# A change to a kernel

A Trainium2 kernel in Tile for eight cores. Each change is traced through the code before it is run; then its result is given, and at the end why.

## The inputs

From the reference program:

~~~python
kernel_name = 'mk_prb_d1_jaxref_r4_f2f730'
~~~

The reference program's inputs, by name, type and shape, before any split over the cores:

~~~text
L0_attn_x: bfloat16 [16, 512, 256]
L0_attn_Wq: bfloat16 [256, 256]
L0_attn_Wk: bfloat16 [256, 256]
L0_attn_Wv: bfloat16 [256, 256]
L0_attn_Wo: bfloat16 [256, 256]
L0_ffn_router_w: bfloat16 [32, 256]
L0_ffn_router_bias: bfloat16 [32]
L0_ffn_gate_w: bfloat16 [32, 128, 256]
L0_ffn_up_w: bfloat16 [32, 128, 256]
L0_ffn_down_w: bfloat16 [32, 256, 128]
L0_ffn_sgate_w: bfloat16 [512, 256]
L0_ffn_sup_w: bfloat16 [512, 256]
L0_ffn_sdown_w: bfloat16 [256, 512]
~~~

## The kernel

This version passes the check below.

~~~python
import math
from contextlib import ExitStack
from concourse import mybir, bass
from concourse.libnrt import ArmIdentity, get_dma_mask_from_physical
BF = mybir.dt.bfloat16
F32 = mybir.dt.float32
I32 = mybir.dt.int32
U32 = mybir.dt.uint32
U16 = mybir.dt.uint16
F16 = mybir.dt.float16
A = mybir.ActivationFunctionType
OP = mybir.AluOpType
AX = mybir.AxisListType
GRP = [list(range(8))]
def input_shard_spec():
    return {"L0_attn_x": (("core_a", "core_b", "hbm"), None, None)}
def kernel(tc, ins, outs):
    nc = tc.nc
    out = outs[0]
    x_d = ins["L0_attn_x"][:, :, :].rearrange("b t d -> (b t) d")
    w_d = {k: ins["L0_" + k] for k in ("attn_Wq", "attn_Wk", "attn_Wv", "attn_Wo", "ffn_router_w", "ffn_router_bias",
                                       "ffn_gate_w", "ffn_up_w", "ffn_down_w", "ffn_sgate_w", "ffn_sup_w", "ffn_sdown_w")}
    with tc.sbuf_pool(name="c", bufs=1) as cp, tc.sbuf_pool(name="w", bufs=2) as wp:
        xt = cp.tile([128, 8, 256], BF, name="xt")
        for b in range(2):
            nc.sync.dma_start(out=xt[:, 4 * b:4 * b + 4, :], in_=x_d[512 * b:512 * b + 512, :].rearrange("(j p) d -> p j d", p=128))
        def load_n(eng, name, src, c, tag=None):
            t = (wp.tile([128, c, src.shape[1]], BF, name=name, tag=tag, bufs=12) if tag else
                 cp.tile([128, c, src.shape[1]], BF, name=name))
            eng.dma_start(out=t[:], in_=src.rearrange("(c p) d -> p c d", p=128))
            return t
        rw = cp.tile([32, 256], BF, name="rw")
        nc.sync.dma_start(out=rw[:], in_=w_d["ffn_router_w"][:, :])
        rb = cp.tile([128, 32], BF, name="rb")
        nc.sync.dma_start(out=rb[:], in_=w_d["ffn_router_bias"][:].partition_broadcast(128))
        wkN = load_n(nc.scalar, "wkN", w_d["attn_Wk"][:, :], 2)
        wqN = load_n(nc.scalar, "wqN", w_d["attn_Wq"][:, :], 2)
        wvN = load_n(nc.scalar, "wvN", w_d["attn_Wv"][:, :], 2)
        dum = cp.tile([128, 1], F32, name="dum")
        nc.vector.memset(dum[:], 0.0)
        nc.scalar.activation(dum[:], dum[:], A.Sin)
        xT = cp.tile([128, 2, 1024], BF, name="xT")
        for c in range(2):
            nc.sync.dma_start_transpose(out=xT[:, c, :], in_=x_d[:, c * 128:(c + 1) * 128])
        gT = cp.tile([128, 2, 4096], BF, name="gT")
        uT = cp.tile([128, 2, 4096], BF, name="uT")
        dT = cp.tile([128, 1, 8192], BF, name="dT")
        g_d = w_d["ffn_gate_w"][:, :, :].rearrange("e h d -> (e h) d")
        u_d = w_d["ffn_up_w"][:, :, :].rearrange("e h d -> (e h) d")
        d_d = w_d["ffn_down_w"][:, :, :].rearrange("e d h -> (e d) h")
        for o in range(4):
            for (t, src) in ((gT, g_d), (uT, u_d)):
                for c in range(2):
                    nc.sync.dma_start_transpose(out=t[:, c, 1024 * o:1024 * o + 1024], in_=src[1024 * o:1024 * o + 1024, c * 128:(c + 1) * 128])
            for c in range(2):
                r = 2048 * o + 1024 * c
                nc.sync.dma_start_transpose(out=dT[:, 0, r:r + 1024], in_=d_d[r:r + 1024, :])
        sgN = load_n(nc.sync, "sgN", w_d["ffn_sgate_w"][:, :], 4, "xg")
        suN = load_n(nc.sync, "suN", w_d["ffn_sup_w"][:, :], 4, "xg")
        sdN = load_n(nc.sync, "sdN", w_d["ffn_sdown_w"][:, :], 2, "xg")
        woN = load_n(nc.sync, "woN", w_d["attn_Wo"][:, :], 2)
        z = cp.tile([128, 128], BF, name="z")
        nc.vector.memset(z[:], 0.0)
        ident = cp.tile([128, 128], BF, name="ident")
        nc.gpsimd.affine_select(out=ident[:], in_=z[:], pattern=[[-1, 128]], compare_op=OP.not_equal, fill=1.0,
                                base=0, channel_multiplier=1)
        pi = cp.tile([128, 2], I32, name="pi")
        nc.gpsimd.iota(pi[:, 0:1], pattern=[[0, 1]], base=0, channel_multiplier=1)
        ti = wp.tile([128, 512], I32, name="ti", tag="y")
        nc.gpsimd.iota(ti[:], pattern=[[1, 512]], base=0, channel_multiplier=0)
        ones = cp.tile([128, 128], BF, name="ones")
        nc.vector.memset(ones[:], 1.0)
        cmask = cp.tile([128, 128], BF, name="cmask")
        nc.gpsimd.affine_select(out=cmask[:], in_=ones[:], pattern=[[1, 128]], compare_op=OP.is_ge, fill=0.0,
                                base=0, channel_multiplier=-1)
        onh = cp.tile([128, 128], F16, name="onh")
        nc.vector.memset(onh[:], 1.0)
        tri = cp.tile([128, 128], F16, name="tri")
        nc.gpsimd.affine_select(out=tri[:], in_=onh[:], pattern=[[1, 128]], compare_op=OP.is_gt, fill=0.0,
                                base=0, channel_multiplier=-1)
        pm = cp.tile([128, 2], I32, name="pm")
        nc.vector.tensor_scalar(out=pm[:, 0:1], in0=pi[:, 0:1], scalar1=7, scalar2=None, op0=OP.bitwise_and)
        nc.vector.tensor_scalar(out=pm[:, 1:2], in0=pi[:, 0:1], scalar1=16, scalar2=None, op0=OP.bitwise_and)
        pf = cp.tile([128, 4], F32, name="pf")
        nc.vector.tensor_scalar(out=pf[:, 0:1], in0=pm[:, 0:1], scalar1=-0.125, scalar2=None, op0=OP.mult)
        nc.vector.tensor_scalar(out=pf[:, 1:2], in0=pm[:, 1:2], scalar1=-0.25 / 16, scalar2=0.25,
                                op0=OP.mult, op1=OP.add)
        nc.vector.memset(pf[:, 2:3], 10000.0)
        ve = cp.tile([128, 8], F32, name="ve")
        mh = cp.tile([128, 4], F32, name="mh")
        nc.vector.memset(mh[:], -0.5)
        nc.gpsimd.tensor_tensor(out=pf[:, 3:4], in0=pf[:, 2:3], in1=pf[:, 0:1], op=OP.pow)
        nc.vector.tensor_scalar(out=pf[:, 3:4], in0=pf[:, 3:4], scalar1=1.0 / (2 * math.pi), scalar2=None, op0=OP.mult)
        ang = wp.tile([128, 512], F32, name="ang", tag="y")
        nc.vector.tensor_scalar(out=ang[:], in0=ti[:], scalar1=pf[:, 3:4], scalar2=pf[:, 1:2], op0=OP.mult, op1=OP.add)
        cs = cp.tile([128, 512], F32, name="cs")
        nc.vector.tensor_scalar(out=cs[:], in0=ang[:], scalar1=12582912.0, scalar2=None, op0=OP.add)
        const_last = nc.vector.scalar_tensor_tensor(out=ang[:], in0=cs[:], scalar=12582912.0, in1=ang[:], op0=OP.subtract, op1=OP.subtract)
        id2i = cp.tile([128, 16], I32, name="id2i")
        nc.gpsimd.iota(id2i[:], pattern=[[256, 4], [0, 4]], base=0, channel_multiplier=2)
        id2 = cp.tile([128, 16], F16, name="id2")
        nc.vector.tensor_copy(out=id2[:], in_=id2i[:])
        iorep = cp.tile([128, 128, 16], F16, name="iorep")
        m16a = cp.tile([128, 8], F16, name="m16a")
        m16 = cp.tile([128, 8], F16, name="m16")
        s16 = cp.tile([128, 8, 16], F16, name="s16")
        s16r = cp.tile([128, 16], F32, name="s16r")
        fold = cp.tile([128, 4, 2, 16], BF, name="fold")
        i4 = ident[:].rearrange("p (a b c) -> p a b c", a=4, b=2)
        foldm = fold[:].rearrange("p a b c -> p (a b c)")
        wqE = cp.tile([128, 2, 512], BF, name="wqE")
        wkE = cp.tile([128, 2, 512], BF, name="wkE")
        wvT = cp.tile([128, 2, 256], BF, name="wvT")
        woT = cp.tile([128, 2, 256], BF, name="woT")
        sgT = cp.tile([128, 2, 512], BF, name="sgT")
        suT = cp.tile([128, 2, 512], BF, name="suT")
        sdT = cp.tile([128, 4, 256], BF, name="sdT")
        rwT = cp.tile([128, 2, 32], BF, name="rwT")
        xn = cp.tile([128, 8, 256], BF, name="xn")
        xnT = cp.tile([128, 2, 512, 2], BF, name="xnT")
        vaug = cp.tile([128, 8, 16, 17], BF, name="vaug")
        res = xn
        acc = cp.tile([128, 8, 256], F32, name="acc")
        st = cp.tile([128, 8, 6], F32, name="st")
        mv = cp.tile([128, 8, 2], F32, name="mv")
        rstd = cp.tile([128, 8], F32, name="rstd")
        nmr = cp.tile([128, 8], F32, name="nmr")
        idx = cp.tile([128, 2, 32, 8], U16, name="idx")
        swr = cp.tile([128, 32], F32, name="swr")
        rbf = cp.tile([128, 32], F32, name="rbf")
        sli = cp.tile([128, 8, 4], I32, name="sli")
        dg = cp.tile([128, 8, 128, 4], BF, name="dg")
        RL = cp.tile([128, 2, 4, 4, 4], F32, name="RL")
        with tc.psum_pool(name="pS", bufs=2) as pS, tc.psum_pool(name="pY", bufs=1) as pY, tc.psum_pool(name="pO", bufs=1) as pO, \
                tc.tile_pool(name="dr", bufs=1, space=bass.MemoryType.DRAM) as dr, ExitStack() as stk:
            gu_cm = ExitStack()
            pM = gu_cm.enter_context(tc.psum_pool(name="pM", bufs=2))
            yd = [dr.tile([4096, 256], BF, name="yd%d" % b) for b in range(2)]
            dve_last = [None]
            rts = {}
            s4s = {}
            pool_last = [None]
            def layernorm(b):
                js = slice(4 * b, 4 * b + 4)
                for j in range(4 * b, 4 * b + 4):
                    nc.vector.bn_stats(out=st[:, j, :], in_=xt[:, j, :])
                    nc.vector.bn_aggr(out=mv[:, j, :], in_=st[:, j, :])
                nc.vector.tensor_scalar(out=ve[:, js], in0=mv[:, js, 1], scalar1=1e-5, scalar2=None, op0=OP.add)
                pool_last[0] = nc.gpsimd.tensor_tensor(out=rstd[:, js], in0=ve[:, js], in1=mh[:, 0:4], op=OP.pow)
                nc.vector.scalar_tensor_tensor(out=nmr[:, js], in0=mv[:, js, 0], scalar=-1.0, in1=rstd[:, js], op0=OP.mult, op1=OP.mult)
            def PP(b):
                return pY
            def TG(b):
                return "y"
            def normalize(b):
                for j in range(4 * b, 4 * b + 4):
                    (nc.gpsimd if b else nc.vector).tensor_scalar(out=xn[:, j, :], in0=xt[:, j, :], scalar1=rstd[:, j:j + 1], scalar2=nmr[:, j:j + 1],
                                            op0=OP.mult, op1=OP.add)
                for kt in range(2):
                    pt = (pY if b else pS).tile([128, 4, 128], BF, name="pt", tag="y" if b else "s")
                    for j in range(4):
                        nc.tensor.transpose(pt[:, j, :], xn[:, 4 * b + j, kt * 128:(kt + 1) * 128], ident[:])
                    if True:
                        nc.scalar.activation(xnT[:, b, :, kt], pt[:].rearrange("p j t -> p (j t)"), A.Copy)
            def load_router():
                pt = pY.tile([128, 2, 32], BF, name="ptr", tag="y")
                for kt in range(2):
                    nc.tensor.transpose(pt[:, kt, :], rw[:, kt * 128:(kt + 1) * 128], ident[0:32, 0:32])
                nc.vector.tensor_copy(out=rwT[:], in_=pt[:])
                ps = pY.tile([128, 32], F32, name="psr", tag="y")
                for kt in range(2):
                    nc.tensor.matmul(ps[:], lhsT=ones[:], rhs=rwT[:, kt, :], start=kt == 0, stop=kt == 1)
                nc.vector.tensor_copy(out=swr[:], in_=ps[:])
                nc.vector.tensor_copy(out=rbf[:], in_=rb[:])
            def wtrans(src, nr, nk, pool, tag):
                pt = pool.tile([128, nk, nr * 128], BF, name="ptw", tag=tag)
                for k in range(nk):
                    for r in range(nr):
                        nc.tensor.transpose(pt[:, k, r * 128:r * 128 + 128], src[:, r, k * 128:k * 128 + 128], ident[:])
                return pt
            def ext(src, dst):
                pt = wtrans(src, 2, 2, pS, "s")
                v = pt[:].rearrange("p k (h i) -> p (k h) i", h=16)
                d = dst[:].rearrange("p k (h i) -> p (k h) i", h=16)
                nc.scalar.activation(d[:, :, 0:16], v[:, :, :], A.Copy)
                nc.scalar.activation(d[:, :, 16:24], v[:, :, 8:16], A.Copy, scale=-1.0)
                nc.scalar.activation(d[:, :, 24:32], v[:, :, 0:8], A.Copy)
            def wcopy(src, dst, nr, nk, pool, tag):
                pt = wtrans(src, nr, nk, pool, tag)
                nc.scalar.activation(dst[:], pt[:], A.Copy)
            def route(b, mid=None):
                js = slice(4 * b, 4 * b + 4)
                def bj(t):
                    return t.unsqueeze(1).to_broadcast([128, 4, 32])
                def be(t):
                    return t.unsqueeze(2).to_broadcast([128, 4, 32])
                pr = PP(b).tile([128, 4, 32], F32, name="pr", tag=TG(b))
                for j in range(4):
                    for kt in range(2):
                        nc.tensor.matmul(pr[:, j, :], lhsT=xT[:, kt, (4 * b + j) * 128:(4 * b + j + 1) * 128], rhs=rwT[:, kt, :],
                                         start=kt == 0, stop=kt == 1)
                t1 = wp.tile([128, 4, 32], F32, name="t1")
                lg = wp.tile([128, 4, 32], F32, name="lg")
                nc.vector.tensor_tensor(out=t1[:], in0=bj(swr[:]), in1=be(nmr[:, js]), op=OP.mult)
                nc.vector.tensor_tensor(out=t1[:], in0=t1[:], in1=bj(rbf[:]), op=OP.add)
                nc.vector.tensor_tensor(out=lg[:], in0=pr[:], in1=be(rstd[:, js]), op=OP.mult)
                nc.vector.tensor_tensor(out=lg[:], in0=lg[:], in1=t1[:], op=OP.add)
                mx = wp.tile([128, 4], F32, name="mx")
                nc.vector.tensor_reduce(out=mx[:], in_=lg[:], axis=AX.X, op=OP.max)
                lgl = nc.vector.tensor_tensor(out=lg[:], in0=lg[:], in1=be(mx[:]), op=OP.subtract)
                ex = wp.tile([128, 4, 32], F32, name="ex")
                nc.scalar.activation(ex[:], lg[:], A.Exp)
                if mid is not None:
                    with tc.issue_after(lgl.ins):
                        mid()
                v8 = wp.tile([128, 4, 8], F32, name="v8")
                i8x = wp.tile([128, 4, 8], U32, name="i8x")
                for j in range(4):
                    nc.vector.max(out=v8[:, j, :], in_=ex[:, j, :])
                for j in range(4):
                    nc.vector.max_index(out=i8x[:, j, :], in_max=v8[:, j, :], in_values=ex[:, j, :])
                ek = wp.tile([128, 4, 4], F16, name="ek")
                nc.vector.tensor_copy(out=ek[:], in_=i8x[:, :, 0:4])
                ohe = wp.tile([128, 32, 16], F16, name="ohe")
                nc.vector.tensor_tensor(out=ohe[:], in0=iorep[:, 0:32, :],
                                        in1=ek[:].rearrange("p j k -> p (j k)").unsqueeze(1).to_broadcast([128, 32, 16]), op=OP.is_equal)
                mk2 = wp.tile([128, 32, 4, 2], F16, name="mk2")
                o4 = ohe[:].rearrange("p e (j k) -> p e j k", j=4)
                nc.vector.tensor_tensor(out=mk2[:], in0=o4[:, :, :, 0:2], in1=o4[:, :, :, 2:4], op=OP.add)
                msk = wp.tile([128, 32, 4], F16, name="msk")
                nc.vector.tensor_tensor(out=msk[:], in0=mk2[:, :, :, 0], in1=mk2[:, :, :, 1], op=OP.add)
                prk = PP(b).tile([128, 4, 32], F32, name="prk", tag=TG(b))
                for jj in range(4):
                    for j2 in range(jj + 1):
                        nc.tensor.matmul(prk[:, jj, :], lhsT=tri[:] if j2 == jj else onh[:], rhs=msk[:, :, j2],
                                         start=j2 == 0, stop=j2 == jj)
                ohid = wp.tile([128, 32, 16], F16, name="ohid")
                nc.vector.tensor_tensor(out=ohid[:], in0=ohe[:], in1=id2[:].unsqueeze(1).to_broadcast([128, 32, 16]), op=OP.mult)
                rk1 = wp.tile([128, 32, 4, 4], F16, name="rk1")
                nc.vector.tensor_tensor(out=rk1[:], in0=ohe[:].rearrange("p e (j k) -> p e j k", j=4),
                                        in1=prk[:].rearrange("p j e -> p e j").unsqueeze(3).to_broadcast([128, 32, 4, 4]), op=OP.mult)
                rk = wp.tile([128, 16], F32, name="rk")
                nc.vector.tensor_reduce(out=rk[:], in_=rk1[:].rearrange("p e j k -> p (j k) e"), axis=AX.X, op=OP.add)
                rkh = wp.tile([128, 16], F16, name="rkh")
                nc.vector.tensor_copy(out=rkh[:], in_=rk[:])
                ohc = wp.tile([128, 128, 16], F16, name="ohc", tag="hs")
                nc.vector.tensor_tensor(out=ohc[:], in0=iorep[:], in1=rkh[:].unsqueeze(1).to_broadcast([128, 128, 16]), op=OP.is_equal)
                plt = PP(b).tile([128, 32], F32, name="plt", tag=TG(b))
                for jk in range(16):
                    nc.tensor.matmul(plt[:], lhsT=ohc[:, :, jk], rhs=ohid[:, :, jk], start=jk == 0, stop=jk == 15)
                lm = wp.tile([128, 8, 32], F16, name="lm")
                nc.vector.tensor_tensor(out=lm[:], in0=plt[:].unsqueeze(1).to_broadcast([128, 8, 32]),
                                        in1=m16[:].unsqueeze(2).to_broadcast([128, 8, 32]), op=OP.mult)
                pix = PP(b).tile([128, 8, 32], F32, name="pix", tag=TG(b))
                nc.tensor.matmul(pix[:].rearrange("p a e -> p (a e)"), lhsT=s16[:].rearrange("p a c -> p (a c)"),
                                 rhs=lm[:].rearrange("p a e -> p (a e)"), start=True, stop=True)
                dve_last[0] = nc.vector.tensor_copy(out=idx[:, b].rearrange("p e a -> p a e"), in_=pix[:])
                sl = wp.tile([128, 16], F32, name="sl")
                nc.vector.scalar_tensor_tensor(out=sl[:], in0=ek[:].rearrange("p j k -> p (j k)"), scalar=128.0, in1=rk[:], op0=OP.mult, op1=OP.add)
                nc.vector.tensor_scalar(out=sli[:, js, :], in0=sl[:].rearrange("p (j k) -> p j k", j=4), scalar1=4095.0, scalar2=None, op0=OP.min)
                rts[b] = (ex, v8, msk, rk)
                return ex, v8, ek, rk
            def route_tail(b, ex, v8, ek, rk):
                js = slice(4 * b, 4 * b + 4)
                zz = wp.tile([128, 4], F32, name="zz")
                nc.vector.tensor_reduce(out=zz[:], in_=ex[:], axis=AX.X, op=OP.add)
                s4 = wp.tile([128, 4], F32, name="s4")
                nc.vector.tensor_reduce(out=s4[:], in_=v8[:, :, 0:4], axis=AX.X, op=OP.add)
                nc.vector.scalar_tensor_tensor(out=s4[:], in0=zz[:], scalar=1e-12, in1=s4[:], op0=OP.mult, op1=OP.max)
                nc.vector.reciprocal(out=s4[:], in_=s4[:])
                s4s[b] = s4
                wk = wp.tile([128, 4, 4], BF, name="wk")
                nc.vector.tensor_tensor(out=wk[:], in0=v8[:, :, 0:4], in1=s4[:].unsqueeze(2).to_broadcast([128, 4, 4]), op=OP.mult)
                for j in range(4):
                    nc.vector.tensor_tensor(out=dg[:, 4 * b + j], in0=idrep[:], in1=wk[:, j, :].unsqueeze(1).to_broadcast([128, 128, 4]), op=OP.mult)
            def vproj(b):
                pv = pS.tile([128, 4, 256], F32, name="pv", tag="s")
                for j in range(4):
                    for kt in range(2):
                        nc.tensor.matmul(pv[:, j, :], lhsT=xnT[:, b, j * 128:j * 128 + 128, kt],
                                         rhs=wvT[:, kt, :], start=kt == 0, stop=kt == 1)
                nc.scalar.activation(vaug[:, 4 * b:4 * b + 4, :, 0:16], pv[:].rearrange("p j (h i) -> p j h i", h=16), A.Copy)
            act_last = [None]
            cnt = [0]
            def swiglu(o, p, n):
                th = wp.tile([128, 256], BF, name="th", bufs=3)
                act_last[0] = nc.scalar.activation(th[:, 0:n], p[:, 0, 0:n], A.Silu)
                nc.vector.tensor_tensor(out=o, in0=th[:, 0:n], in1=p[:, 1, 0:n], op=OP.mult)
            def moe_group(b, q):
                xg = wp.tile([128, 512, 2], BF, name="xg", bufs=12)
                nc.gpsimd.indirect_copy(xg[:], xnT[:, b], idx[:, b, 4 * q:4 * q + 4, :].rearrange("p e a -> p (e a)"),
                                        i_know_this_is_slow=True)
                y = wp.tile([128, 4, 256], BF, name="y")
                py = pS.tile([128, 4, 256], F32, name="py", tag="s")
                for e2 in range(2):
                    p = pM.tile([128, 2, 256], F32, name="gu", tag="gu")
                    for (s, w) in ((0, gT), (1, uT)):
                        for ee in range(2):
                            e4 = 2 * e2 + ee
                            e = 4 * q + e4
                            for kt in range(2):
                                nc.tensor.matmul(p[:, s, ee * 128:ee * 128 + 128], lhsT=w[:, kt, e * 128:e * 128 + 128],
                                                 rhs=xg[:, e4 * 128:e4 * 128 + 128, kt], start=kt == 0, stop=kt == 1)
                    hh = wp.tile([128, 256], BF, name="hh", bufs=3)
                    swiglu(hh[:], p, 256)
                    for ee in range(2):
                        e = 4 * q + 2 * e2 + ee
                        nc.tensor.matmul(py[:, 2 * e2 + ee, :], lhsT=hh[:, ee * 128:ee * 128 + 128], rhs=dT[:, 0, e * 256:e * 256 + 256],
                                         start=True, stop=True)
                    if e2 == 0:
                        nc.scalar.activation(y[:, 0:2, :], py[:, 0:2, :], A.Copy)
                    else:
                        nc.vector.tensor_copy(out=y[:, 2:4, :], in_=py[:, 2:4, :])
                nc.sync.dma_start(out=yd[b][512 * q:512 * q + 512, :].rearrange("(e c) d -> c e d", e=4), in_=y[:])
            qs, ks = {}, {}
            def qk(b, g, src=None):
                gs = slice(g * 128, (g + 1) * 128) if isinstance(g, int) else bass.ds(g * 128, 128)
                if b == 0 and src is None:
                    pk = pM.tile([128, 512], F32, name="pk", tag="gu")[:]
                    pq = pM.tile([128, 512], F32, name="pq", tag="gu")[:]
                else:
                    p = pS.tile([128, 2, 512], F32, name="pqk", tag="s")
                    pk, pq = p[:, 0, :], p[:, 1, :]
                for (p, w) in ((pk, wkE), (pq, wqE)):
                    for kt in range(2):
                        nc.tensor.matmul(p, lhsT=w[:, kt, gs], rhs=xnT[:, b, :, kt] if src is None else src[:, :, kt], start=kt == 0, stop=kt == 1)
                kc = wp.tile([128, 512], BF, name="kc")
                qs[b, str(g)] = wp.tile([128, 512], BF, name="qs", tag="qs" if src is None else "xg", bufs=4 if src is None else 12)
                ks[b, str(g)] = wp.tile([128, 512], BF, name="ks", tag="ks" if src is None else "xg", bufs=4 if src is None else 12)
                nc.vector.tensor_tensor(out=kc[:], in0=pk, in1=cs[:], op=OP.mult)
                nc.vector.tensor_tensor(out=qs[b, str(g)][:], in0=pq, in1=cs[:], op=OP.mult)
                p2 = pO.tile([128, 512], F32, name="pk2", tag="o")
                nc.tensor.matmul(p2[:], lhsT=foldm, rhs=kc[:], start=True, stop=True)
                nc.scalar.activation(ks[b, str(g)][:], p2[:], A.Copy)
                return qs[b, str(g)], ks[b, str(g)]
            def attn_group(b, g):
                k_, q_ = ks[b, str(g)], qs[b, str(g)]
                E = wp.tile([128, 4, 1280], BF, name="E")
                eo = [0, 512, 1024, 896]
                def score(dst, h, j):
                    nc.tensor.matmul(dst, lhsT=k_[32 * h:32 * h + 32, 128 * j:128 * j + 128],
                                     rhs=q_[32 * h:32 * h + 32, 128 * j:512], start=True, stop=True)
                for js, n in (((0,), 512), ((1, 3), 512), ((2,), 256)):
                    for hp in range(2):
                        cnt[0] += 1
                        if b and cnt[0] % 3 == 2:
                            ps = p3.tile([128, 2, 512], F32, name="ps", tag="s3")
                        else:
                            ps = pS.tile([128, 2, 512], F32, name="ps", tag="s")
                        o = 0
                        for j in js:
                            for h2 in range(2):
                                score(ps[:, h2, o:o + 512 - 128 * j], 2 * hp + h2, j)
                            o += 512 - 128 * j
                        act_last[0] = nc.scalar.activation(E[:, 2 * hp:2 * hp + 2, eo[js[0]]:eo[js[0]] + n], ps[:, :, 0:n], A.Exp, scale=0.25)
                for j in range(4):
                    nc.vector.tensor_tensor(out=E[:, :, eo[j]:eo[j] + 128], in0=E[:, :, eo[j]:eo[j] + 128],
                                            in1=cmask[:].unsqueeze(1).to_broadcast([128, 4, 128]), op=OP.mult)
                po = pO.tile([128, 4, 4, 17], F32, name="po", tag="o")
                for i in range(4):
                    for h in range(4):
                        for j in range(i + 1):
                            c0 = eo[j] + 128 * (i - j)
                            nc.tensor.matmul(po[:, i, h, :], lhsT=E[:, h, c0:c0 + 128],
                                             rhs=vaug[:, 4 * b + j, 4 * g + h, :], start=j == 0, stop=j == i)
                rl = RL[:, b, g]
                nc.vector.reciprocal(out=rl, in_=po[:, :, :, 16])
                nc.vector.tensor_tensor(out=osb[:, b, :, 4 * g:4 * g + 4, :], in0=po[:, :, :, 0:16],
                                        in1=rl.unsqueeze(3).to_broadcast([128, 4, 4, 16]), op=OP.mult)
            def shared(b):
                hs = wp.tile([128, 4, 512], BF, name="hs")
                for c in range(4):
                    for h in range(2):
                        p = pM.tile([128, 2, 256], F32, name="gu", tag="gu")
                        for (s, w) in ((0, sgT), (1, suT)):
                            for kt in range(2):
                                nc.tensor.matmul(p[:, s, :], lhsT=w[:, kt, c * 128:c * 128 + 128],
                                                 rhs=xnT[:, b, h * 256:h * 256 + 256, kt], start=kt == 0, stop=kt == 1)
                        swiglu(hs[:, c, h * 256:h * 256 + 256], p, 256)
                return hs
            def base(b, hs, yks=None, tiles=range(4)):
                for i in tiles:
                    pc = pY.tile([128, 256], F32, name="pc", tag="y")
                    ts = slice(i * 128, i * 128 + 128)
                    mm = [(hs[:, c, ts], sdT[:, c, :]) for c in range(4)]
                    if yks is not None:
                        mm += [(dg[:, 4 * b + i, :, k], yks[i][:, k, :]) for k in range(4)]
                    for n, (l, r) in enumerate(mm):
                        nc.tensor.matmul(pc[:], lhsT=l, rhs=r, start=n == 0, stop=n == len(mm) - 1)
                    nc.vector.tensor_tensor(out=acc[:, 4 * b + i, :], in0=pc[:], in1=xt[:, 4 * b + i, :], op=OP.add)
            def final(b):
                oT = wp.tile([128, 2, 512], BF, name="oT", bufs=1)
                for kt in range(2):
                    pt = pO.tile([128, 4, 128], BF, name="pt", tag="o")
                    for i in range(4):
                        nc.tensor.transpose(pt[:, i, :], osb[:, b, i, 8 * kt:8 * kt + 8, :], ident[:])
                    nc.vector.tensor_copy(out=oT[:, kt, :], in_=pt[:].rearrange("p j t -> p (j t)"))
                for i in range(0, 4, 2):
                    pf2 = (pY if i else pO).tile([128, 2, 256], F32, name="pf2", tag="y" if i else "o")
                    for ii in range(2):
                        ts = slice((i + ii) * 128, (i + ii) * 128 + 128)
                        for kt in range(2):
                            nc.tensor.matmul(pf2[:, ii, :], lhsT=oT[:, kt, ts], rhs=woT[:, kt, :], start=kt == 0, stop=kt == 1)
                    nc.vector.tensor_tensor(out=res[:, 4 * b + i:4 * b + i + 2, :], in0=pf2[:], in1=acc[:, 4 * b + i:4 * b + i + 2, :], op=OP.add)
            def guard(b):
                ck = wp.tile([128, 80], F32, name="ck")
                rl = RL[:, b].rearrange("p g i h -> p (g i h)")
                nc.vector.tensor_scalar(out=ck[:, 64:80], in0=rts[b][3][:], scalar1=127.5, scalar2=None, op0=OP.is_lt)
                nc.vector.tensor_scalar(out=ck[:, 0:64], in0=rl, scalar1=1e-25, scalar2=None, op0=OP.is_ge)
                nc.vector.scalar_tensor_tensor(out=ck[:, 0:64], in0=rl, scalar=1e25, in1=ck[:, 0:64], op0=OP.is_le, op1=OP.mult)
                cn = wp.tile([128, 1], F32, name="cn")
                nc.vector.tensor_reduce(out=cn[:], in_=ck[:], axis=AX.X, op=OP.add)
                cb = wp.tile([128, 1], BF, name="cb")
                nc.vector.tensor_copy(out=cb[:], in_=cn[:])
                pg = pY.tile([1, 1], F32, name="pg", tag="y")
                nc.tensor.matmul(pg[:], lhsT=cb[:], rhs=ones[:, 0:1], start=True, stop=True)
                ci = wp.tile([1, 1], I32, name="ci")
                nc.vector.tensor_scalar(out=ci[:], in0=pg[:], scalar1=10239.5, scalar2=None, op0=OP.is_ge)
                return nc.values_load(ci[:], min_val=0, max_val=1)
            def fallback(b, hs):
                wd = wp.tile([128, 4, 32], F32, name="wd", bufs=1)
                ex, v8, msk, rk = rts[b]
                nc.vector.tensor_tensor(out=wd[:], in0=ex[:], in1=msk[:].rearrange("p e j -> p j e"), op=OP.mult)
                nc.vector.tensor_tensor(out=wd[:], in0=wd[:], in1=s4s[b][:].unsqueeze(2).to_broadcast([128, 4, 32]), op=OP.mult)
                base(b, hs)
                kio = wp.tile([128, 512], I32, name="kio", tag="y")
                nc.gpsimd.iota(kio[:], pattern=[[1, 512]], base=0, channel_multiplier=0)
                kif = wp.tile([128, 512], F32, name="kif", tag="y")
                nc.vector.tensor_copy(out=kif[:], in_=kio[:])
                thi = wp.tile([128, 4], I32, name="thi", bufs=1)
                nc.gpsimd.iota(thi[:], pattern=[[128, 4]], base=0, channel_multiplier=1)
                thr = wp.tile([128, 4], F32, name="thr", bufs=1)
                nc.vector.tensor_copy(out=thr[:], in_=thi[:])
                with tc.For_i(0, 4) as g:
                    q_, k_ = qk(b, g, xnT[:, b])
                    vg = wp.tile([128, 4, 4, 17], BF, name="vg", tag="th", bufs=3)
                    nc.vector.tensor_copy(out=vg[:], in_=vaug[:, 4 * b:4 * b + 4, bass.ds(g * 4, 4), :])
                    with tc.For_i(0, 4) as i:
                        neg = wp.tile([128, 512], F32, name="neg", tag="E")
                        nc.vector.tensor_scalar(out=neg[:], in0=kif[:], scalar1=thr[:, bass.ds(i, 1)], scalar2=-1e30, op0=OP.is_gt, op1=OP.mult)
                        qi = wp.tile([128, 128], BF, name="qi", tag="th", bufs=3)
                        nc.vector.tensor_copy(out=qi[:], in_=q_[:, bass.ds(i * 128, 128)])
                        og = wp.tile([128, 4, 16], BF, name="og", tag="th", bufs=3)
                        for h in range(4):
                            hs = slice(32 * h, 32 * h + 32)
                            ps = pS.tile([128, 512], F32, name="ps", tag="s")
                            nc.tensor.matmul(ps[:], lhsT=qi[hs, :], rhs=k_[hs, :], start=True, stop=True)
                            sm = wp.tile([128, 512], F32, name="sm", tag="E")
                            nc.vector.tensor_tensor(out=sm[:], in0=ps[:], in1=neg[:], op=OP.add)
                            mx = wp.tile([128, 1], F32, name="amx")
                            nc.vector.tensor_reduce(out=mx[:], in_=sm[:], axis=AX.X, op=OP.max)
                            nm = wp.tile([128, 1], F32, name="anm")
                            nc.gpsimd.tensor_scalar(out=nm[:], in0=mx[:], scalar1=-0.25, scalar2=None, op0=OP.mult)
                            P = wp.tile([128, 512], BF, name="P", tag="hh", bufs=3)
                            nc.scalar.activation(P[:], sm[:], A.Exp, bias=nm[:], scale=0.25)
                            pt = pY.tile([128, 4, 128], BF, name="pt", tag="y")
                            for j in range(4):
                                nc.tensor.transpose(pt[:, j, :], P[:, 128 * j:128 * j + 128], ident[:])
                            PT = wp.tile([128, 4, 128], BF, name="PT", tag="hh", bufs=3)
                            nc.scalar.activation(PT[:], pt[:], A.Copy)
                            po = pO.tile([128, 17], F32, name="po", tag="o")
                            for j in range(4):
                                nc.tensor.matmul(po[:], lhsT=PT[:, j, :], rhs=vg[:, j, h, :], start=j == 0, stop=j == 3)
                            rl = wp.tile([128, 1], F32, name="arl")
                            nc.vector.reciprocal(out=rl[:], in_=po[:, 16:17])
                            nc.scalar.activation(og[:, h, :], po[:, 0:16], A.Copy, scale=rl[:])
                        nc.vector.tensor_copy(out=osb[:, b, bass.ds(i, 1), bass.ds(g * 4, 4), :].rearrange("p i h d -> p (i h) d"), in_=og[:])
                with tc.For_i(0, 32) as e:
                    we = wp.tile([128, 4], F32, name="we")
                    nc.vector.tensor_copy(out=we[:], in_=wd[:, :, bass.ds(e, 1)].rearrange("p i e -> p (i e)"))
                    gu = wp.tile([128, 2, 2, 128], BF, name="gue", tag="xg", bufs=12)
                    nc.vector.tensor_copy(out=gu[:, 0], in_=gT[:, :, bass.ds(e * 128, 128)])
                    nc.vector.tensor_copy(out=gu[:, 1], in_=uT[:, :, bass.ds(e * 128, 128)])
                    de = wp.tile([128, 256], BF, name="de", tag="xg", bufs=12)
                    nc.vector.tensor_copy(out=de[:], in_=dT[:, 0, bass.ds(e * 256, 256)])
                    for h in range(2):
                        p = pS.tile([128, 2, 512], F32, name="gu", tag="s")
                        for s in range(2):
                            for kt in range(2):
                                nc.tensor.matmul(p[:, s, 0:256], lhsT=gu[:, s, kt, :],
                                                 rhs=xnT[:, b, h * 256:h * 256 + 256, kt], start=kt == 0, stop=kt == 1)
                        hh = wp.tile([128, 256], BF, name="hh", tag="hh", bufs=3)
                        th = wp.tile([128, 256], BF, name="th", bufs=3)
                        nc.scalar.activation(th[:], p[:, 0, 0:256], A.Tanh, scale=0.5)
                        sg = wp.tile([128, 256], F32, name="sg", tag="E")
                        nc.vector.scalar_tensor_tensor(out=sg[:], in0=th[:], scalar=1.0, in1=p[:, 0, 0:256], op0=OP.add, op1=OP.mult)
                        nc.vector.scalar_tensor_tensor(out=hh[:], in0=sg[:], scalar=0.5, in1=p[:, 1, 0:256], op0=OP.mult, op1=OP.mult)
                        for ii in range(2):
                            i = 2 * h + ii
                            py = pY.tile([128, 256], F32, name="py", tag="y")
                            nc.tensor.matmul(py[:], lhsT=hh[:, 128 * ii:128 * ii + 128], rhs=de[:], start=True, stop=True)
                            ac = acc[:, 4 * b + i, :]
                            nc.vector.scalar_tensor_tensor(out=ac, in0=py[:], scalar=we[:, i:i + 1], in1=ac, op0=OP.mult, op1=OP.add)
                final(b)
            last = [None]
            def gather(b):
                yks = []
                for i in range(4):
                    yk = wp.tile([128, 4, 256], BF, name="yk", tag="xg", bufs=12)
                    yks.append(yk)
                    for k in range(4):
                        last[0] = nc.gpsimd.indirect_dma_start(out=yk[:, k, :], out_offset=None, in_=yd[b][:, :],
                                                               in_offset=bass.IndirectOffsetOnAxis(ap=sli[:, 4 * b + i, k:k + 1], axis=0))
                return yks
            nc.scalar.activation(cs[:], ang[:], A.Sin, scale=-6.2831845)
            nc.vector.tensor_reduce(out=s16r[:], in_=ident[:].rearrange("p (a b) -> p b a", a=8), axis=AX.X, op=OP.add)
            nc.vector.tensor_copy(out=s16[:], in_=s16r[:].unsqueeze(1).to_broadcast([128, 8, 16]))
            for s in range(2):
                const_last = nc.vector.tensor_tensor(out=fold[:, :, s, :], in0=i4[:, :, 0, :], in1=i4[:, :, 1, :], op=OP.add)
            ext(wkN, wkE)
            ext(wqN, wqE)
            with tc.issue_after(const_last.ins):
                layernorm(0)
                load_router()
            rstd0 = pool_last[0]
            normalize(0)
            wcopy(wvN, wvT, 2, 2, pO, "o")
            with tc.issue_after(rstd0.ins):
                nc.gpsimd.memset(vaug[:, :, :, 16], 1.0)
                nc.gpsimd.tensor_copy(out=iorep[:], in_=ti[:, 0:128].unsqueeze(2).to_broadcast([128, 128, 16]))
                idrep = cp.tile([128, 128, 4], BF, name="idrep")
                nc.gpsimd.affine_select(out=m16a[:], in_=onh[:, 0:8], pattern=[[-16, 8]], compare_op=OP.is_ge, fill=0.0,
                                        base=0, channel_multiplier=1)
                nc.gpsimd.affine_select(out=m16[:], in_=m16a[:], pattern=[[16, 8]], compare_op=OP.is_ge, fill=0.0,
                                        base=15, channel_multiplier=-1)
            osb = wp.tile([128, 2, 4, 16, 16], BF, name="osb", bufs=1)
            qk(0, 0)
            vproj(0)
            rt0 = route(0, lambda: layernorm(1))
            idx0 = dve_last[0]
            qk(0, 1)
            attn_group(0, 0)
            with tc.issue_after(idx0.ins):
                rt1 = route(1)
            normalize(1)
            for g in range(1, 4):
                if g < 3:
                    qk(0, g + 1)
                attn_group(0, g)
            with tc.issue_after(act_last[0].ins):
                for q in range(8):
                    moe_group(0, q)
                wcopy(sgN, sgT, 4, 2, pO, "o")
                wcopy(suN, suT, 4, 2, pO, "o")
                wcopy(sdN, sdT, 2, 4, pO, "o")
                wcopy(woN, woT, 2, 2, pO, "o")
                hs0 = shared(0)
                for q in range(8):
                    moe_group(1, q)
                hs1 = shared(1)
            silu_last = act_last[0]
            gu_cm.close()
            p3 = stk.enter_context(tc.psum_pool(name="p3", bufs=1))
            yA = gather(0)
            yB = gather(1)
            tc.hold_ready_signals(GRP, behind=last[0].ins)
            nc.scalar.activation(idrep[:], ident[:].unsqueeze(2).to_broadcast([128, 128, 4]), A.Copy)
            vproj(1)
            qk(1, 0)
            qk(1, 1)
            with tc.issue_after(dve_last[0].ins):
                route_tail(0, *rt0)
                route_tail(1, *rt1)
            qk(1, 2)
            qk(1, 3)
            base(0, hs0, yA)
            final(0)
            PA = {}
            for k in range(128):
                a = ArmIdentity(k, n=128)
                PA[a.logical] = a.pa
            pid = nc.sync.partition_id()
            def send(pieces):
                for arm in tc.SwitchCoreId([mybir.EngineType.Pool]):
                    r = arm.logical % 8
                    t = PA[arm.logical - r]
                    m = get_dma_mask_from_physical(arm.pa.phys, t.phys)
                    for (d, j0, n, sem) in pieces:
                        cc.remote_dma(d[:, r], res[:, j0:j0 + n, :], remote_sem=sem, pid=t.pnc,
                                      routing_id=t.rid, dma_engine_mask=m)
                    if r == 0:
                        tot = 0
                        for s in range(8):
                            tot += bin(get_dma_mask_from_physical(PA[arm.logical + s].phys, t.phys)).count("1")
                        for (d, j0, n, sem) in pieces:
                            cc.wait_inc(sem, tot, acquire=[d])
                with tc.If(pid == 0):
                    for (d, j0, n, sem) in pieces:
                        bb, j1 = j0 // 4, j0 % 4
                        nc.sync.dma_start(out=out[:, :, :].rearrange("(r b) t d -> b r (t d)", b=2)[bb, :, 32768 * j1:32768 * (j1 + n)].rearrange("r (a f) -> r a f", a=8),
                                          in_=obuf[bb, :, j1:j1 + n].rearrange("r j p d -> r (j p d)").rearrange("r (a f) -> r a f", a=8))
            obuf = nc.dram_tensor("obuf", [2, 8, 4, 128, 256], BF)
            dA, dB = [obuf[b].rearrange("r j p d -> p r j d") for b in range(2)]
            with tc.collective(replica_groups=GRP, shared_outs=[obuf[:, :, :, :, :]], sems=3) as cc:
                for g in range(4):
                    with tc.issue_after(silu_last.ins):
                        attn_group(1, g)
                    if g == 0:
                        ok = guard(0)
                        with tc.If(ok < 1, preferred_fallthrough_block=False):
                            fallback(0, hs0)
                        send([(dA, 0, 4, cc.sems[0])])
                    if g in (1, 2):
                        base(1, hs1, yB, (2 * g - 2, 2 * g - 1))
                ok = guard(1)
                final(1)
                with tc.If(ok < 1, preferred_fallthrough_block=False):
                    fallback(1, hs1)
                send([(dB[:, :, 0:2], 4, 2, cc.sems[1]), (dB[:, :, 2:4], 6, 2, cc.sems[2])])
~~~

## The check

Each version is built for the chip and then run in the instruction-level simulator with its race detector on. The run must end, and the outputs must be finite and agree with the reference within bounds. A version can fail by a data race, a semaphore race, a deadlock, NaN or inf, wrong values, a read of memory that it has not written, or a refusal by the build. The simulator fills memory that was never written with NaN and refuses most reads of bytes that still belong to an earlier tile. Tile gives a tile its slot at its first write; tiles of one tag take their slots in the order in which the code first writes them, while other ready work may be reordered; a deadlock over slots is found when the kernel is built.

## Change 1, to the kernel above

~~~diff
--- before.py
+++ after.py
@@ -333,10 +333,11 @@
                 nc.tensor.matmul(p2[:], lhsT=foldm, rhs=kc[:], start=True, stop=True)
                 nc.scalar.activation(ks[b, str(g)][:], p2[:], A.Copy)
                 return qs[b, str(g)], ks[b, str(g)]
-            def attn_group(b, g):
+            Es = {}
+            eo = [0, 512, 1024, 896]
+            def scores(b, g):
                 k_, q_ = ks[b, str(g)], qs[b, str(g)]
-                E = wp.tile([128, 4, 1280], BF, name="E")
-                eo = [0, 512, 1024, 896]
+                E = Es[b, g] = wp.tile([128, 4, 1280], BF, name="E")
                 def score(dst, h, j):
                     nc.tensor.matmul(dst, lhsT=k_[32 * h:32 * h + 32, 128 * j:128 * j + 128],
                                      rhs=q_[32 * h:32 * h + 32, 128 * j:512], start=True, stop=True)
@@ -356,6 +357,8 @@
                 for j in range(4):
                     nc.vector.tensor_tensor(out=E[:, :, eo[j]:eo[j] + 128], in0=E[:, :, eo[j]:eo[j] + 128],
                                             in1=cmask[:].unsqueeze(1).to_broadcast([128, 4, 128]), op=OP.mult)
+            def pv_group(b, g):
+                E = Es[b, g]
                 po = pO.tile([128, 4, 4, 17], F32, name="po", tag="o")
                 for i in range(4):
                     for h in range(4):
@@ -388,13 +391,16 @@
                     for n, (l, r) in enumerate(mm):
                         nc.tensor.matmul(pc[:], lhsT=l, rhs=r, start=n == 0, stop=n == len(mm) - 1)
                     nc.vector.tensor_tensor(out=acc[:, 4 * b + i, :], in0=pc[:], in1=xt[:, 4 * b + i, :], op=OP.add)
-            def final(b):
-                oT = wp.tile([128, 2, 512], BF, name="oT", bufs=1)
-                for kt in range(2):
-                    pt = pO.tile([128, 4, 128], BF, name="pt", tag="o")
-                    for i in range(4):
-                        nc.tensor.transpose(pt[:, i, :], osb[:, b, i, 8 * kt:8 * kt + 8, :], ident[:])
-                    nc.vector.tensor_copy(out=oT[:, kt, :], in_=pt[:].rearrange("p j t -> p (j t)"))
+            oTs = {}
+            def out_t(b, kt):
+                if kt == 0:
+                    oTs[b] = wp.tile([128, 2, 512], BF, name="oT", bufs=1)
+                pt = pO.tile([128, 4, 128], BF, name="pt", tag="o")
+                for i in range(4):
+                    nc.tensor.transpose(pt[:, i, :], osb[:, b, i, 8 * kt:8 * kt + 8, :], ident[:])
+                nc.vector.tensor_copy(out=oTs[b][:, kt, :], in_=pt[:].rearrange("p j t -> p (j t)"))
+            def proj(b):
+                oT = oTs[b]
                 for i in range(0, 4, 2):
                     pf2 = (pY if i else pO).tile([128, 2, 256], F32, name="pf2", tag="y" if i else "o")
                     for ii in range(2):
@@ -402,6 +408,10 @@
                         for kt in range(2):
                             nc.tensor.matmul(pf2[:, ii, :], lhsT=oT[:, kt, ts], rhs=woT[:, kt, :], start=kt == 0, stop=kt == 1)
                     nc.vector.tensor_tensor(out=res[:, 4 * b + i:4 * b + i + 2, :], in0=pf2[:], in1=acc[:, 4 * b + i:4 * b + i + 2, :], op=OP.add)
+            def final(b):
+                out_t(b, 0)
+                out_t(b, 1)
+                proj(b)
             def guard(b):
                 ck = wp.tile([128, 80], F32, name="ck")
                 rl = RL[:, b].rearrange("p g i h -> p (g i h)")
@@ -529,14 +539,16 @@
             rt0 = route(0, lambda: layernorm(1))
             idx0 = dve_last[0]
             qk(0, 1)
-            attn_group(0, 0)
+            scores(0, 0)
             with tc.issue_after(idx0.ins):
                 rt1 = route(1)
             normalize(1)
             for g in range(1, 4):
                 if g < 3:
                     qk(0, g + 1)
-                attn_group(0, g)
+                scores(0, g)
+                pv_group(0, g - 1)
+            pv_group(0, 3)
             with tc.issue_after(act_last[0].ins):
                 for q in range(8):
                     moe_group(0, q)
@@ -592,18 +604,25 @@
             obuf = nc.dram_tensor("obuf", [2, 8, 4, 128, 256], BF)
             dA, dB = [obuf[b].rearrange("r j p d -> p r j d") for b in range(2)]
             with tc.collective(replica_groups=GRP, shared_outs=[obuf[:, :, :, :, :]], sems=3) as cc:
-                for g in range(4):
-                    with tc.issue_after(silu_last.ins):
-                        attn_group(1, g)
-                    if g == 0:
-                        ok = guard(0)
-                        with tc.If(ok < 1, preferred_fallthrough_block=False):
-                            fallback(0, hs0)
-                        send([(dA, 0, 4, cc.sems[0])])
-                    if g in (1, 2):
-                        base(1, hs1, yB, (2 * g - 2, 2 * g - 1))
+                with tc.issue_after(silu_last.ins):
+                    scores(1, 0)
+                    scores(1, 1)
+                pv_group(1, 0)
+                ok = guard(0)
+                with tc.If(ok < 1, preferred_fallthrough_block=False):
+                    fallback(0, hs0)
+                send([(dA, 0, 4, cc.sems[0])])
+                scores(1, 2)
+                pv_group(1, 1)
+                base(1, hs1, yB, (0, 1))
+                scores(1, 3)
+                pv_group(1, 2)
+                out_t(1, 0)
+                base(1, hs1, yB, (2, 3))
+                pv_group(1, 3)
                 ok = guard(1)
-                final(1)
+                out_t(1, 1)
+                proj(1)
                 with tc.If(ok < 1, preferred_fallthrough_block=False):
                     fallback(1, hs1)
                 send([(dB[:, :, 0:2], 4, 2, cc.sems[1]), (dB[:, :, 2:4], 6, 2, cc.sems[2])])
~~~

### Trace

1. The diff, hunk by hunk.
 - `attn_group` is split. `scores(b, g)` keeps the score matmuls, the Exp and the causal mask, and stores its tile in `Es[b, g]` (SBUF pool `wp`, tag "E").
 - `pv_group(b, g)` takes the tile back, fills `po` (pool `pO`, tag "o"), and writes `RL` and `osb`.
 - `final` is split into `out_t(b, kt)` (tile `oT`, `bufs=1`; `pt`, tag "o") and `proj(b)` (`pf2`, `res`).
 - The batch 0 loop becomes `scores(0, g)` followed by `pv_group(0, g - 1)`, with `pv_group(0, 3)` after it.
 - The batch 1 section is unrolled. `scores(1, 0)` and `scores(1, 1)` precede `pv_group(1, 0)`, `guard(0)`, the `If` with `fallback(0, hs0)`, and `send`. `scores(1, 2)`, `pv_group(1, 1)` and the rest follow.

2. Do names and constants still resolve? `eo = [0, 512, 1024, 896]` moves to the enclosing scope, and both halves read it. `E = Es[b, g]` is set by `scores` before each `pv_group` with the same key: (0,0) before the loop, (0,1) to (0,3) inside it, and (1,0) to (1,3) in order. `rl` and `po` stay in `pv_group`. `oTs[b]` is created at `kt == 0`, which every sequence calls first. Names are in order.

3. How many "E" slots exist? The pool is `tc.sbuf_pool(name="w", bufs=2)`, and `wp.tile([128, 4, 1280], BF, name="E")` gives no `bufs`. That leaves two slots, each 4 x 1280 x 2 = 10240 bytes per partition. The fallback tiles tagged "E" (`neg`, `sm`, `sg`) name no `bufs` either, so they share these two.

4. Batch 0, by hand. `scores(0, 0)` takes slot 0. At g=1, `scores(0, 1)` takes slot 1 and `pv_group(0, 0)` reads slot 0. At g=2, `scores(0, 2)` needs slot 0, whose last readers are the matmuls of `pv_group(0, 0)`; these stand earlier and need only `vaug` and `po`. At g=3, `scores(0, 3)` waits for `pv_group(0, 1)`, likewise earlier. `pv_group(0, 2)` and `pv_group(0, 3)` end the batch. The single "o" slot alternates between `pk2` of `qk(0, g + 1)`, evacuated by the Copy to `ks`, and `po`, evacuated into `osb`. No tile holds "o" while asking for another. `act_last[0]` is still set by the last Exp of group 3. Batch 0 closes.

5. Does early `out_t(1, 0)` read `osb` heads before they exist? It reads `8 * kt:8 * kt + 8`, heads 0 to 7, which are groups 0 and 1. `pv_group(1, 0)` and `pv_group(1, 1)` write these earlier in the code. Heads 8 to 15 are read by `out_t(1, 1)`, after `pv_group(1, 3)`. The `oT` slot was last used by `final(0)` inside the fallback, and its reads end there. This holds.

6. `guard(1)` reads `RL[:, 1]`, complete after `pv_group(1, 3)`. `proj(1)` reads `acc` for rows 4 to 7, written by `base(1, hs1, yB, (0, 1))` and `(2, 3)`, both earlier. It also uses "o" and "y" without nesting.

7. The batch 1 opening, on tag "E". `scores(1, 0)` takes one slot, call it A, and `scores(1, 1)` takes the other, B. `pv_group(1, 0)` reads A, after which A can be freed. B holds `Es[1, 1]`, whose readers are the matmuls of `pv_group(1, 1)`, placed after the `If` and `send`.
 Inside the `If`, `fallback(0, hs0)` runs, in the inner loop over i:
 `neg = wp.tile([128, 512], F32, name="neg", tag="E")`, written by `tensor_scalar`;
 then, for each h, `sm = wp.tile([128, 512], F32, name="sm", tag="E")`, written by `nc.vector.tensor_tensor(out=sm[:], in0=ps[:], in1=neg[:], op=OP.add)`.
 The question is whether two free slots exist for `neg` and `sm`. `neg` can have A. `sm` at h=0 reads `neg` while being first written, and `neg` is read again at h=1, 2 and 3, so A stays occupied. B is the only other slot, and it still belongs to `Es[1, 1]`.

8. Could `pv_group(1, 1)` run ahead of the `If` and free B? Its `po` has tag "o" in pool `pO`, `bufs=1`. Inside the fallback, `pk2` of `qk(b, g, xnT[:, b])`, `po` and final's `pt` also use tag "o", and they come earlier in the code. Tiles of one tag are first written in code order, so `po` of group (1,1) is first written after those of the `If`. A tile `If` is scheduled as one discrete unit, so outside instructions cannot be placed between its contents. The release of B therefore comes after the `If`, while `sm` inside the `If` needs it.

9. Could `scores(1, 1)` instead be delayed past the `If`? Its "E" tile precedes `neg` and `sm` in code order, so its first write comes before theirs. The order is fixed from both sides.
 The fallback rarely runs, but both the body and its slots are laid out when the kernel is built, so the taken branch does not matter.
 In the code before the change, `attn_group(1, 0)` finished with its E before the `If`, and the next E was first written after it, leaving both slots for `neg` and `sm`.

10. The second fallback: at `fallback(1, hs1)` all of `Es[1, 0..3]` have been read by `pv_group(1, 3)` and earlier, so two slots are available. Only the first one is blocked. The `sg` loop in `fallback(0)` also uses tag "E".

11. Weighing: names, heads, batch 0 rotation and the `oT` split all close. The one fault is a slot cycle on tag "E": `sm` waits for the release of `Es[1, 1]`, which waits for `pv_group(1, 1)`, which waits for the "o" tiles inside the same `If`. It holds on every schedule and is met while slots are assigned at build. The forecast is a deadlock.

Verdict before the run: it deadlocks (chance of passing: 4 in 100).

### Result

The version deadlocked.

~~~text
concourse.bass_interp.DeadlockException: Deadlock detected!
Tile ps_2889 (needed by I-2890, InstMatmult from kernel.py::342) is waiting for a slot of tag 's3' of pool 'p3' (bufs=1); all of that tag's slots are held by ps_2873.
Tile neg_2105 (needed by I-2030, BassTileConditionalBlock from kernel.py::612) is waiting for a slot of tag 'E' of pool 'w' (bufs=2); only 1 of that tag's slots is held (by E_1928), but this control-flow block can't start until as many are free as its body uses.
If the tiles on a line above must be live at the same time, raise bufs= for their tag or give some of them another tag.
Core 0, ins I-2289, BassTileSwitchBlock from kernel.py::586 deadlocked waiting for instruction I-2288, InstTensorTensor from kernel.py::410 to complete in instruction I-2289
Core 0, ins I-2289, BassTileSwitchBlock from kernel.py::586 deadlocked waiting for instruction I-2282, InstTensorTensor from kernel.py::410 to complete in instruction I-2289
Core 0, ins I-2866, BassTileConditionalBlock from kernel.py::599 deadlocked waiting for instruction I-2810, InstRemoteWaitInc from kernel.py::598 to complete in instruction I-2866
Core 0, ins I-2866, BassTileConditionalBlock from kernel.py::599 deadlocked waiting for instruction I-2615, InstRemoteWaitInc from kernel.py::598 to complete in instruction I-2866
~~~

## Trying a fix

Step 7 found this slot cycle on tag 'E'. The message's E_1928 is the tile of `scores(1, 1)`, and neg_2105 belongs to the first fallback, whose block at kernel.py::612 asks for both 'E' slots. Deferring `scores(1, 1)` past `send` frees the second; the 's3' line is a likely consequence.

~~~diff
--- before.py
+++ after.py
@@ -607,5 +607,4 @@
                 with tc.issue_after(silu_last.ins):
                     scores(1, 0)
-                    scores(1, 1)
                 pv_group(1, 0)
                 ok = guard(0)
@@ -613,4 +612,6 @@
                     fallback(0, hs0)
                 send([(dA, 0, 4, cc.sems[0])])
+                with tc.issue_after(silu_last.ins):
+                    scores(1, 1)
                 scores(1, 2)
                 pv_group(1, 1)
~~~

Before the `If`, `pv_group(1, 0)` has read the only live E tile, so both slots can be free for `neg` and `sm`. Afterwards `scores(1, 1)` and `scores(1, 2)` take the two slots, and `scores(1, 3)` waits only for the earlier `pv_group(1, 1)`. No space is added, and the order of the score tiles on 's' and 's3' stays. A second fault hidden around the early `out_t(1, 0)` is the remaining risk, and it looks small. Chance of passing: 90 in 100.

The patched version passed the check.

The run confirms that with `scores(1, 1)` placed after `send` the kernel builds and passes; it was not run on a chip. The 's3' line vanished with the rest, which fits a consequence but does not prove it. The patch cures the fault and keeps the split and the later rotation. It gives up issuing `scores(1, 1)` before `pv_group(1, 0)`.

## Why change 1 failed

The rule that decides the case comes from the message: a control-flow block whose body first writes all its tiles of a tag starts only when as many slots of that tag are free as its body uses. Work written after the block cannot supply them when its own tiles come behind the block's in tag order. Before the change, the `pv` matmuls of `attn_group(1, 0)` read its `E` before the `If`, and the next `E` came after it.

On a chip. The build stops while the instructions are being ordered, so no program exists and nothing reaches a chip.

The trace in hindsight. The forecast was right, by the real cause. Steps 3, 7 and 8 decided it, and they hold.

The message names the block as waiting to start for `neg`, where step 7 let `neg` have the free slot and stopped at `sm`; the block-start rule was not printed before the result, and the count of two needed is the same.

Step 8's exclusion of `pv_group(1, 1)` running ahead, through tag "o", fits the result but is not named by the message. The "s3" tile was not traced. The patched version passed after moving `scores(1, 1)` alone, which bears out that its tile was the one held across the `If`.

To carry over. When a change starts a tile before a conditional block and reads it only after, count that tag's slots left free against the slots of it that the block's body uses, including a fallback that rarely runs.
